# A change to a kernel

A Trainium2 kernel in raw Bass for eight cores. Each change is traced through the code before it is run; then its result is given, and at the end why.

## The inputs

From the reference program:

~~~python
kernel_name = 'mk_vit_tower_postln_d1_tok_img1024_r4_9bffa8'
~~~

The reference program's inputs, by name, type and shape, before any split over the cores:

~~~text
x: float32 [32, 3, 256, 256]
L0_tok_scharr: float32 [2, 1, 3, 3]
L0_attn_qkv_w: float32 [768, 256]
L0_attn_qkv_b: float32 [768]
L0_attn_proj_w: float32 [256, 256]
L0_attn_proj_b: float32 [256]
L0_ffn_router_weight: float32 [16, 256]
L0_ffn_e_bias: float32 [16]
L0_ffn_gate_w: float32 [16, 128, 256]
L0_ffn_up_w: float32 [16, 128, 256]
L0_ffn_down_w: float32 [16, 256, 128]
L0_ffn_sh_gate_w: float32 [256, 256]
L0_ffn_sh_up_w: float32 [256, 256]
L0_ffn_sh_down_w: float32 [256, 256]
~~~

## The kernel

This version passes the check below. Parts that the changes do not touch are left out, as marked.

~~~python
import concourse.bass as bass
from concourse import mybir
from contextlib import ExitStack
F32 = mybir.dt.float32
F32R = mybir.dt.float32r
BF16 = mybir.dt.bfloat16
ALU = mybir.AluOpType
ACT = mybir.ActivationFunctionType
AXX = mybir.AxisListType.X
AXY = mybir.AxisListType.XY
RMAX = bass.bass_isa.ReduceOp.max
P = 128
B = 32
# ... lines 14 to 16 left out
T = B * N
H, D = 16, 16
G, J = 4, 4
E, I = 16, 128
# ... lines 21 to 24 left out
OWN = B // NCORES
# ... lines 26 to 35 left out
DIRECT = [*range(OWN), B - 2, B - 1]
LATER = [n for n in range(B) if n not in DIRECT]
BATCHES = [LATER[8 * b:8 * b + 8] for b in range(4)]
# ... lines 39 to 54 left out
def quant_scalars(dve, link, mx, nmn, scale, inv, tmp, rest, done=None):
# ... lines 56 to 58 left out
    link(nc.vector.reciprocal(inv, scale))
# ... lines 60 to 63 left out
    link(nc.vector.reciprocal(rest, rest))
# ... lines 65 to 70 left out
def build(nc, x, scharr, qkv_w, qkv_b, qkv_b_col, proj_w, proj_b_col, router_t, e_bias, gate_t, up_t, down_t, out):
    hs = nc.dram_tensor("edges_scratch", (P, KC, OWN * N), F32).ap()
    qkv_s = nc.dram_tensor("qkv_scratch", (B, P, 6, N), F32).ap()
    ws = nc.dram_tensor("expert_weights_scratch", (OCH, E, CH), F32).ap()
    with ExitStack() as whole:
# ... lines 76 to 85 left out
        omx = keep("attn_max", [P, 2 * len(DIRECT) + len(BATCHES)])
        omn = keep("attn_min", [P, 2 * len(DIRECT) + len(BATCHES)])
# ... lines 88 to 99 left out
        rden_of, most_of, least_of = (k_place[2].bitcast(F32)[:, 512 * (t + 1):512 * (t + 2)] for t in range(3))
# ... lines 101 to 113 left out
        with ExitStack() as ab:
# ... lines 115 to 117 left out
            cmax = sb("cmax", [P, KC, B])
# ... lines 119 to 122 left out
            with ExitStack() as st:
# ... lines 124 to 156 left out
                HALF = B // 2
                with nc.Block() as block:
# ... lines 159 to 187 left out
                    def _(pool):
# ... lines 189 to 201 left out
                        nc.gpsimd.affine_select(out=own[:, :, :], in_=own[:, :, :], compare_op=ALU.is_ge, fill=0.0, base=0,
                                                pattern=[[-D, 2], [-32, J]], channel_multiplier=1).then_inc(s_mask, 1)
                        pool.wait_ge(s_mask, 2)
                        nc.gpsimd.affine_select(out=own[:, :, :], in_=own[:, :, :], compare_op=ALU.is_ge, fill=0.0, base=D - 1,
                                                pattern=[[D, 2], [32, J]], channel_multiplier=-1).then_inc(s_mask, 1)
# ... lines 207 to 210 left out
                        for r in range(3):
                            nc.gpsimd.memset(V[r][:, :, :, D:D + 1], 1.0)
                            nc.gpsimd.memset(V[r][:, :, :, D + 1:32], 0.0)
# ... lines 214 to 230 left out
                    def _(act):
# ... lines 232 to 241 left out
                        def high(i, a):
                            act.wait_ge(s_gray[a], i + 1)
                            act.wait_ge(s_conv[2 * a + 1], i)
                            nc.scalar.copy(gh[a][:, :, :], gray[a][:, :, :]).then_inc(s_gh[a], 1)
                        act.wait_ge(s_zero, 1)
                        for a in range(2):
                            nc.scalar.copy(gray[a][:, :, 0:C + 2:C + 1], diag[:, 0:2, 0:2]).then_inc(s_border, 1)
# ... lines 249 to 256 left out
                        nc.scalar.copy(bh[:, :, :, :], band[:, :, :, :]).then_inc(s_bh, 1)
# ... lines 258 to 379 left out
            with ExitStack() as st:
# ... lines 381 to 403 left out
                w_parts = [(k, wT[:, k, :], slice(0, 4 * P)) for k in range(KC)]
                w_parts += [(k, wT[:, 2, 2 * P * k:2 * P * k + 2 * P], slice(4 * P, 6 * P)) for k in range(KC)]
                with nc.Block() as block:
# ... lines 407 to 449 left out
                    def _(act):
                        act.wait_ge(s_cs, 2)
                        for k, ps, cols in w_parts:
                            nc.scalar.activation(whi[:, k, cols], ps, ACT.Copy, scale=csc[:, k:k + 1]).then_inc(s_wh, 1)
# ... lines 454 to 482 left out
                    def _(dve):
# ... lines 484 to 487 left out
                        nc.vector.reciprocal(cinv[:, :], csc[:, :]).then_inc(s_cs, 1)
# ... lines 489 to 492 left out
                        for q, (k, ps, cols) in enumerate(w_parts):
                            dve.wait_ge(s_wh, q + 1)
                            nc.vector.scalar_tensor_tensor(wlo[:, k, cols], ps, csc[:, k:k + 1], whi[:, k, cols].bitcast(F32),
# ... lines 496 to 530 left out
                    @block.gpsimd
                    def _(pool):
                        def excess(n, q):
                            o = over[n % 2][:, q, :, :]
                            first, second = (qk[n % QB][:, :, 2 * q + u, :] for u in range(2))
                            if n > 0:
                                pool.wait_ge(s_mm, 4 * (n - 1) + 2 * q + (2 if n < NCH - 1 else 0))
                            pool.wait_ge(s_qk, 4 * n + 2 * q + 2)
                            nc.gpsimd.tensor_tensor(o, first, second, ALU.subtract).then_inc(s_dif, 1)
                            pool.wait_ge(s_dif, 2 * n + q + 1)
                            nc.gpsimd.tensor_scalar(o, o, BIG, 0.0, ALU.min, ALU.max).then_inc(s_over, 1)
                        pool.wait_ge(s_cs, 2)
                        nc.gpsimd.tensor_scalar(xa[:, 0, :], hT[:, 0, 0:CH], cinv[:, 0:1], MAGIC, ALU.mult, ALU.add).then_inc(s_xa, 2)
                        pool.wait_ge(s_xa, 2)
                        nc.gpsimd.tensor_scalar(xr[0][:, 0, :], xa[:, 0, :], 1.0, -MAGIC, ALU.mult, ALU.add).then_inc(s_xr, 1)
                        for n in range(NCH):
                            for q in range(2):
                                excess(n, q)
                    @block.sync
                    def _(sp):
                        for n in range(NCH):
                            a = n % 2
                            sp.wait_ge(s_qk, 4 * n + 4)
                            sp.dma_start(qkv_s[2 * n:2 * n + 2, :, 0:4, :].rearrange("i p m t -> p i m t"), qk[n % QB][:, :, :, :]).then_inc(s_qst[n % QB], 16)
                            sp.wait_ge(s_vt, 2 * n + 2)
                            sp.dma_start(qkv_s[2 * n:2 * n + 2, :, 4:6, :].rearrange("i p t c -> p i t c"),
                                         vt[a][:, :, :].rearrange("p (i t) c -> p i t c", i=2)).then_inc(s_vst[a], 16)
                            if n == 2:
                                sp.wait_ge(s_qst[0], 16)
                                sp.wait_ge(s_vst[0], 16)
                                load(sp, 0)
                                load(sp, 1)
        lows = (("gate", [P, KC, NE, I]), ("up", [P, KC, NE, I]), ("down", [P, NE, C]), ("router", [P, KC, E]))
        with ExitStack() as place:
            graw, uraw, draw, rraw = (place.enter_context(nc.sbuf_tensor(f"{n}_raw", shape, F32)) for n, shape in lows)
        glo, ulo, dlo, rlo = (keep(f"{n}_lo", shape, F32R) for n, shape in lows)
        ghi, uhi, dhi, rhi = (keep(f"{n}_hi", shape, F32R) for n, shape in lows)
        def flat(t):
            if len(t.shape) == 4:
                return t[:, :, :, :].rearrange("p a e i -> p (a e i)")
            return t[:, :, :].rearrange("p a b -> p (a b)")
        s_sl, s_whi, s_ws = sem("ffn_staged"), sem("split_hi"), sem("expert_weights_stored")
        PIECES = 4
        HP = KC * NE * I // PIECES
        pieces = [(rraw, rhi, rlo, router_t, slice(0, KC * E))]
        for q in range(PIECES):
            for raw_, hi, lo, dram in ((graw, ghi, glo, gate_t), (uraw, uhi, ulo, up_t), (draw, dhi, dlo, down_t)):
                pieces.append((raw_, hi, lo, dram, slice(q * HP, q * HP + HP)))
        LOAD_FROM, SPLIT_FROM = 2, 6
        with ExitStack() as at:
            def sb(name, shape, dt=F32):
                return at.enter_context(nc.sbuf_tensor(name, shape, dt))
            def ps(name, shape, dt=F32):
                return at.enter_context(nc.psum_tensor(name, shape, dt))
            exta = sb("qkv_ext_all", [P, 2, 3])
            qinv, qrest, qtmp = (sb(n, [P, 3]) for n in ("qkv_inv", "qkv_rest", "qkv_tmp"))
            esc = sb("exp_scale", [P, 1])
            Q = [sb(f"Q{r}", [P, G, N], BF16) for r in range(3)]
            qT = [sb(f"qT{r}", [P, G, N], BF16) for r in range(3)]
            nm = [sb(f"neg_max{a}", [P, 2, H]) for a in range(2)]
            other = sb("attn_other", [P, 2, C])
            pr_ = [sb(f"probs{a}", [P, J, 2, N]) for a in range(2)]
            ot = [sb(f"ot{a}", [P, 2, N]) for a in range(2)]
            rden = [sb(f"rden{a}", [P, 2 * 2 * J]) for a in range(2)]
            pS = [ps(f"pS{a}", [P, 2, N]) for a in range(2)]
            pST = [ps(f"pST{a}", [P, 2, 2, N]) for a in range(2)]
            pO = ps("pO", [P, 2, N])
            pM = ps("pM", [P, 512])
            zT = pM[:, :].bitcast(BF16).rearrange("p (g q) -> p g q", g=G)
            s_ext, s_all, s_inv, s_qsc = (sem(n) for n in ("ext_ready", "ext_reduced", "qkv_inverses", "qkv_scales"))
            s_extT, s_rows = sem("ext_T"), sem("ext_rows_ready")
            ext_row, ext_rows = ot[0][0:6, 0, 0:1], ot[0][0:6, 1, 0:P]
            s_kr, s_k0 = sem("first_k_rounded"), sem("first_K_written")
            s_rnd, s_ki, s_qq, s_vq = (sem(n) for n in ("qkv_rounded", "k_int", "q_int", "v_int"))
            LEAD = 16
            WARM = 2
            s_only = [sem(f"single_heads_placed{r}") for r in range(2)]
            s_batch = sem("batch_scaled")
            s_S, s_red, s_hi, s_m, s_z, s_qT = (sem(n) for n in ("S_done", "S_reduced", "max_high", "max_parts", "max_T", "qT_ready"))
            s_st, s_exp, s_pv, s_ot, s_r, s_nc, s_norm = (sem(n) for n in (
# ... lines 611 to 616 stand in the diff
                @block.sync
                def _(sp):
                    def room(n):
                        sp.wait_ge(s_qq, 2 * (n - 2) + 2)
                        if n == 2:
                            sp.wait_ge(s_k0, 2)
                        else:
                            sp.wait_ge(s_ki, 2 * (n - 2))
                        sp.wait_ge(s_vq, n - 1)
                    for a in range(3):
                        sp.wait_ge(s_qst[a], 16 * len(range(a, NCH, 3)))
                    for a in range(2):
                        sp.wait_ge(s_vst[a], 16 * (NCH // 2))
                    def place(n):
                        sp.wait_ge(s_qq, 2 * n + 2)
                        if n >= 2:
                            sp.wait_ge(s_S, 16 * (n - 1))
                        for j in Q_only:
                            sp.dma_start(Q_only[j][n % 2][32 * j:32 * j + 32, :, :], Q[n % 3][32 * j:32 * j + 32, :, :]).then_inc(s_only[n % 2], 16)
                    for n in range(B):
                        place(n)
                        if n + 2 < B:
                            room(n + 2)
                            load(sp, n + 2)
                        k = n - LOAD_FROM
                        if 0 <= k < len(pieces):
                            raw_, _, _, dram, cols = pieces[k]
                            sp.dma_start(flat(raw_)[:, cols], flat(dram)[:, cols]).then_inc(s_sl, 16)
                @block.gpsimd
                def _(pool):
                    pool.wait_ge(s_inv, 1)
                    def rounds(n, parts):
                        r = n % 2
                        pool.wait_ge(s_ld[r], 16 * (n // 2 + 1))
                        for t in parts:
                            nc.gpsimd.tensor_scalar(raw[r][:, 2 * t:2 * t + 2, :], raw[r][:, 2 * t:2 * t + 2, :],
                                                    qinv[:, t:t + 1], MAGIC, ALU.mult, ALU.add).then_inc(s_rnd, 1)
                    def q_ints(n):
                        if n >= 3:
                            pool.wait_ge(s_st, 8 * (n - 2))
                        for gm in range(2):
                            nc.gpsimd.tensor_scalar(Q[n % 3][:, gm::2, :], raw[n % 2][:, 0:2, :], own1[:, gm:gm + 1], ownm[:, gm:gm + 1],
                                                    ALU.mult, ALU.add).then_inc(s_qq, 1)
                    def k_ints(n):
                        if n >= 3:
                            pool.wait_ge(s_st, 8 * (n - 2))
                        for gm in range(2):
                            nc.gpsimd.tensor_scalar(K[n % 3][:, gm::2, :], raw[n % 2][:, 2:4, :], own1[:, gm:gm + 1], kone[:, gm:gm + 1],
                                                    ALU.mult, ALU.add).then_inc(s_ki, 1)
                    def v_ints(n):
                        if n >= 3:
                            pool.wait_ge(s_pv, 4 * (n - 2))
                        nc.gpsimd.tensor_scalar(V[n % 3][:, :, :, 0:D], raw[n % 2][:, 4:6, :].rearrange("p t (h d) -> p t h d", d=D),
                                                1.0, -MAGIC, ALU.mult, ALU.add).then_inc(s_vq, 1)
                    parts_at = Tm[:, :, :, :].rearrange("p q g c -> p (q g c)").rearrange("p (a x) -> p a x", x=2 * P)[:, :, D:D + 2 * (P - D)]
                    parts_at = parts_at.rearrange("p a (s x) -> p a s x", s=2)
                    def part_of(k, m):
                        return parts_at[:, m::2, :, k:k + 32 * (J - 1) + 1:32]
                    def max_parts(n, m):
                        maxima = nm[n % 2][:, :, 8 * m:8 * m + 8].rearrange("p q (s j) -> p q s j", s=2)
                        pool.wait_ge(s_red, 16 * n + 8 * m + 8)
                        if n > 0:
                            pool.wait_ge(s_z, 2 * (n - 1) + m + 1)
                        nc.gpsimd.tensor_scalar(part_of(0, m), maxima, 1.0, 0.0, ALU.mult, ALU.add).then_inc(s_hi, 1)
                        pool.wait_ge(s_hi, 2 * n + m + 1)
                        nc.gpsimd.tensor_tensor(part_of(1, m), maxima, part_of(0, m), ALU.subtract).then_inc(s_m, 1)
# ... lines 683 to 688 stand in the diff
                    pool.wait_ge(s_rnd, 1)
                    q_ints(0)
                    rounds(1, (1,))
                    pool.wait_ge(s_rnd, 2)
                    k_ints(1)
                    rounds(0, (2,))
                    pool.wait_ge(s_rnd, 3)
                    v_ints(0)
                    rounds(1, (0,))
                    max_parts(0, 0)
                    pool.wait_ge(s_rnd, 4)
                    q_ints(1)
                    rounds(1, (2,))
                    pool.wait_ge(s_rnd, 5)
                    v_ints(1)
                    rounds(2, range(3))
                    for n in range(B):
                        max_parts(n, 1)
                        if n + 2 < B:
                            pool.wait_ge(s_rnd, 3 * n + 8)
                            k_ints(n + 2)
                            q_ints(n + 2)
                            v_ints(n + 2)
                        if n + 3 < B:
                            rounds(n + 3, (0,))
                        if n + 1 < B:
                            max_parts(n + 1, 0)
                        if n + 3 < B:
                            rounds(n + 3, (1, 2))
                        for b in range(len(BATCHES)):
                            if n == BATCHES[b][-1] + 2:
                                scale_batch(b)
                        k = n - SPLIT_FROM
                        if 0 <= k < len(pieces):
                            raw_, hi, lo, _, cols = pieces[k]
                            pool.wait_ge(s_whi, k + 1)
                            nc.gpsimd.tensor_tensor(flat(lo)[:, cols], flat(raw_)[:, cols], flat(hi).bitcast(F32)[:, cols],
                                                    ALU.subtract)
                @block.tensor
                def _(pe):
                    def S_room(n, c):
                        if c == 0:
                            if n == 0:
                                pe.wait_ge(s_k0, 2)
                            else:
                                pe.wait_ge(s_ki, 2 * n)
                            pe.wait_ge(s_qq, 2 * n + 2)
                        if 16 * n + c >= 2:
                            pe.wait_ge(s_red, 16 * n + c - 1)
                    def S_half(n, c, qt):
                        r, g, j = n % 3, c // J, head_of(c)
                        rows = slice(32 * j, 32 * j + 32)
                        return nc.tensor.matmul(pS[c % 2][:, qt, :], Q[r][rows, g, qt * P:qt * P + P], K[r][rows, g, :],
                                                start=True, stop=True)
                    def busy(c):
                        keep_clock(nc, 1, pS[c % 2][:, :, 0:160], identb, pint[:, :, 0:160])
                    def S(n, c):
                        S_room(n, c)
                        if n < WARM:
                            busy(c)
                        S_half(n, c, 0)
                        S_half(n, c, 1).then_inc(s_S, 1)
                    def S_full(n, c):
                        S_room(n, c)
                        pe.wait_ge(s_only[n % 2], 32 * (n // 2 + 1))
                        if n < WARM:
                            busy(c)
                        for qt in range(2):
                            last = nc.tensor.matmul(pS[c % 2][:, qt, :], Q_only[head_of(c)][n % 2][:, c // J, qt * P:qt * P + P], K[n % 3][:, c // J, :],
                                                    start=True, stop=True)
                        last.then_inc(s_S, 1)
                    def Z(n, m):
# ... lines 761 to 766 stand in the diff
                            for qt in range(2):
                                last = nc.tensor.transpose(zT[:, g, qt * P:qt * P + P], Tm[:, qt, g, :], identb[:, :])
                        last.then_inc(s_z, 1)
                    def ST_room(n, g, h2):
                        if g % 2 == 0 and h2 == 0:
                            pe.wait_ge(s_qT, 2 * n + g // 2 + 1)
                        if 8 * n + 2 * g + h2 >= 2:
                            pe.wait_ge(s_exp, 8 * n + 2 * g + h2 - 1)
                    def ST_part(n, g, h2, kt, j):
                        r, rows = n % 3, slice(32 * (2 * h2 + j), 32 * (2 * h2 + j) + 32)
                        return nc.tensor.matmul(pST[h2][:, j, kt, :], K[r][rows, g, kt * P:kt * P + P], qT[r][rows, g, :],
                                                start=True, stop=True)
                    def ST(n, g, h2):
                        ST_room(n, g, h2)
                        for kt in range(2):
                            for j in range(2):
                                last = ST_part(n, g, h2, kt, j)
                        last.then_inc(s_st, 1)
                    def S_and_ST(ahead, c, n, g, h2):
                        S_room(ahead, c)
                        if n < WARM:
                            busy(c)
                        S_half(ahead, c, 0)
                        ST_room(n, g, h2)
                        for j in range(2):
                            ST_part(n, g, h2, 0, j)
                        S_half(ahead, c, 1).then_inc(s_S, 1)
                        for j in range(2):
                            last = ST_part(n, g, h2, 1, j)
                        last.then_inc(s_st, 1)
                    def PV(n, g, kt):
                        r = n % 3
                        if kt == 0:
                            if g == 0:
                                pe.wait_ge(s_vq, n + 1)
                            pe.wait_ge(s_exp, 8 * n + 2 * g + 2)
                            if g % 2 == 0:
                                pe.wait_ge(s_ot, 2 * n + g // 2)
                        for j in range(J):
                            last = nc.tensor.matmul(pO[32 * j:32 * j + 32, g % 2, :], V[r][:, kt, 8 * (g // 2) + 2 * j + g % 2, :],
                                                    pr_[g % 2][:, j, kt, :], start=(kt == 0), stop=(kt == 1))
                        if kt == 1:
                            last.then_inc(s_pv, 1)
                    def R(n, h):
                        pe.wait_ge(s_ot, 2 * n + h + 1)
                        pe.wait_ge(s_qT, min(2 * n + h + 3, 2 * B))
                        if n == B - 1:
                            pe.wait_ge(s_norm, 2 * n + h)
                        for qt in range(2):
                            for g in range(2):
                                c = (qt * 2 + g) * P
                                last = nc.tensor.transpose(pM[:, c:c + P], ot[h][:, g, qt * P:qt * P + P], ident[:, :])
                        last.then_inc(s_r, 1)
                    pe.wait_ge(s_ext, 2)
                    nc.tensor.transpose(pM[0:6, 0:P], ext[:, :, :].rearrange("p e t -> p (e t)"), ident[:, :]).then_inc(s_extT, 1)
                    keep_clock(nc, 2, pST[0][:, 0, :, :], identb, pint[:, :, :])
                    pe.wait_ge(s_rows, 2)
                    nc.tensor.transpose(pM[:, 0:6], ext_rows, ident[0:6, 0:6]).then_inc(s_all, 1)
                    keep_clock(nc, 18, pST[0][:, 0, :, :], identb, pint[:, :, :])
                    order = [0, 1, 2, 3, 4, 6, 5] + list(range(7, 16))
                    for c in range(LEAD):
                        if c >= 6 and HEADS[c] in Q_only:
                            S_full(0, c)
                            continue
                        S(0, c)
                        keep_clock(nc, 2 if c < 6 else 1, pST[c % 2][:, 0, :, 0:160], identb, pint[:, :, 0:160])
                        if c == 12:
                            Z(0, 0)
                    for n in range(B):
                        for slot in range(16):
                            ahead, c = n + (slot + LEAD) // 16, (slot + LEAD) % 16
                            k = order[slot]
                            if k % 2 == 0:
                                if ahead < B:
                                    S_and_ST(ahead, c, n, k // 4, k // 2 % 2)
                                else:
                                    ST(n, k // 4, k // 2 % 2)
                            elif ahead < B:
                                S_full(ahead, c)
                            if k % 2 == 1 and k > 3:
                                PV(n, k // 4 - 1, k // 2 % 2)
                            elif k % 2 == 1 and n > 0:
                                PV(n - 1, 3, k // 2)
                            elif k % 2 == 1:
# ... lines 851 to 859 stand in the diff
                    PV(B - 1, 3, 0)
                    PV(B - 1, 3, 1)
                    R(B - 1, 1)
# ... lines 863 to 870 stand in the diff
                            nc.scalar.activation(pr_[g % 2][:, 2 * h2:2 * h2 + 2, :, :], pST[h2][:, :, :, :], ACT.Exp,
                                                 scale=esc[:, 0:1]).then_inc(s_exp, 1)
                    def evac(n, h):
                        act.wait_ge(s_pv, 4 * n + 2 * h + 2)
                        if n > 0:
                            act.wait_ge(s_r, 2 * n + h - 1)
                        nc.scalar.copy(ot[h][:, :, :], pO[:, :, :]).then_inc(s_ot, 1)
                    act.wait_ge(s_kr, 1)
                    nc.scalar.activation(K[0][:, 1::2, :], raw[0][:, 2:4, :], ACT.Identity, bias=kone[:, 1:2],
# ... lines 880 to 890 stand in the diff
                            raw_, hi, _, _, cols = pieces[k]
                            act.wait_ge(s_sl, 16 * (k + 1))
                            nc.scalar.copy(flat(hi)[:, cols], flat(raw_)[:, cols]).then_inc(s_whi, 1)
                        exps(n, 3)
                    evac(B - 1, 1)
                @block.vector
                def _(dve):
                    link = linker(dve)
                    for e, parts_ in enumerate((mx, nmn)):
                        last = nc.vector.tensor_reduce(ext[:, e, :], parts_[:, :, :].rearrange("p (t u) n -> p t (u n)", u=2), AXX, ALU.max)
                        last.then_inc(s_ext, 1)
                    dve.wait_ge(s_extT, 1)
                    nc.vector.reduce_max(ext_row, pM[0:6, 0:P], AXX).then_inc(s_rows, 1)
                    dve.wait_ge(s_rows, 1)
                    nc.vector.tensor_copy(ext_rows, ext_row.broadcast_to([6, P])).then_inc(s_rows, 1)
                    dve.wait_ge(s_all, 1)
                    link(nc.vector.tensor_copy(exta[:, :, :].rearrange("p e t -> p (e t)"), pM[:, 0:6]))
                    quant_scalars(dve, link, exta[:, 0, :], exta[:, 1, :], qsc[:, :], qinv[:, :], qtmp[:, :], qrest[:, :], s_inv)
                    dve.wait_ge(s_inv, 1)
                    dve.wait_ge(s_ld[0], 16)
                    nc.vector.tensor_scalar(raw[0][:, 2:4, :], raw[0][:, 2:4, :], qinv[:, 1:2], MAGIC, ALU.mult, ALU.add).then_inc(s_kr, 1)
                    dve.wait_ge(s_kr, 1)
                    nc.vector.tensor_scalar(K[0][:, 0::2, :], raw[0][:, 2:4, :], own1[:, 0:1], kone[:, 0:1],
                                            ALU.mult, ALU.add).then_inc(s_k0, 1)
                    nc.vector.scalar_tensor_tensor(esc[:, :], qsc[:, 0:1], D ** -0.5, qsc[:, 1:2], ALU.mult, ALU.mult).then_inc(s_qsc, 1)
                    def reduce(n, c):
                        h = J * (c // J) + head_of(c)
                        dve.wait_ge(s_S, 16 * n + c + 1)
                        if n >= 2 and c % 8 == 0:
                            dve.wait_ge(s_m, 2 * (n - 2) + c // 8 + 1)
                        nc.vector.tensor_reduce(nm[n % 2][:, :, h], pS[c % 2][:, :, :], AXX, ALU.max, negate=True).then_inc(s_red, 1)
                    def addq(n, m):
                        gs = slice(2 * m, 2 * m + 2)
                        dve.wait_ge(s_z, 2 * n + m + 1)
                        if n >= 3:
# ... lines 926 to 938 stand in the diff
                        out_ = attn_of(n)[:, :, P * h:P * h + P].rearrange("p t (u d) -> p t u d", d=D)
                        nc.vector.tensor_tensor_reduce(out_, src[:, :, 0:D].rearrange("p (t u) d -> p t u d", t=2),
                                                       rden[h][:, :].rearrange("p (t u) -> p t u", t=2).unsqueeze(3).broadcast_to([P, 2, 8, D]),
                                                       1.0, -BIG, ALU.mult, ALU.max, omx[:, k:k + 1]).then_inc(s_norm, 1)
                    def minimum(n, h):
                        dve.wait_ge(s_norm, 2 * n + h + 1)
# ... lines 945 to 959 stand in the diff
                        if c == 13:
                            addq(0, 0)
                    for n in range(B):
                        for slot in range(16):
                            if n + 1 < B:
# ... lines 965 to 988 stand in the diff
                        norm(B - 1, h)
                        minimum(B - 1, h)
                    linked(link)
        with ExitStack() as ff:
            def sb(name, shape, dt=F32):
                return ff.enter_context(nc.sbuf_tensor(name, shape, dt))
            def ps(name, shape, dt=F32):
                return ff.enter_context(nc.psum_tensor(name, shape, dt))
            eb = sb("e_bias_all", [P, E])
            oext, oexta = sb("attn_ext", [P, 2]), sb("attn_ext_all", [P, 2])
            osc, oinv, orest, otmp = (sb(n, [P, 1]) for n in ("attn_scale", "attn_inv", "attn_rest", "attn_tmp"))
            psc = sb("proj_scale_all", [P, KC])
            spread = [sb(f"weight_of_expert{a}", [P, CH]) for a in range(2)]
            lower4 = sb("lower4", [P, 4, 4])
            v_place = [V[r][:, :, :, :].rearrange("p t h d -> p (t h d)") for r in range(3)]
            edges_own = k_place[0].bitcast(F32).rearrange("p (k t) -> p k t", k=KC)
            yo, x1T = (k_place[1].bitcast(F32)[:, a * NT * C:(a + 1) * NT * C] for a in range(2))
            yo, x1T = yo.rearrange("p (t c) -> p t c", t=NT), x1T.rearrange("p (k t) -> p k t", k=KC)
            sl, sc_ = ([k_place[2].bitcast(F32)[:, a * CH:(a + 1) * CH] for a in r] for r in ((0, 1), (2, 3)))
            xh = [sb(f"h1T_hi{a}", [P, KC, CH], F32R) for a in range(2)]
            xl = [sb(f"h1T_lo{a}", [P, KC, CH], F32R) for a in range(2)]
            h1 = [v_place[a].rearrange("p (t c) -> p t c", t=NT) for a in range(2)]
            ys = v_place[2].rearrange("p (t c) -> p t c", t=NT)
            raw_place = [raw[r][:, :, :].rearrange("p a n -> p (a n)") for r in range(2)]
            oqT = raw_place[0][:, NT * E * E:].bitcast(BF16).rearrange("p (k t) -> p k t", k=KC)
            prod = [raw_place[1][:, a * CH:(a + 1) * CH] for a in range(2)]
            cT = raw_place[1][0:E, 2 * CH:3 * CH]
            oq = Tm[:, :, :, :].rearrange("p q g c -> p (q g c)").rearrange("p (t c) -> p t c", t=NT)
            st6, mv, rs = sb("ln_stats", [P, NT, 6]), sb("ln_mv", [P, NT, 2]), sb("ln_rstd", [P, NT])
            st6b, mvb, rsb = sb("ln2_stats", [P, NT, 6]), sb("ln2_mv", [P, NT, 2]), sb("ln2_rstd", [P, NT])
            sg, scb = (sb(n, [P, NT, E]) for n in ("scores", "scores_biased"))
            msk, picked = sb("scores_masked", [P, NT, E + 4]), sb("scores_picked", [P, NT, E + 4])
            top8 = sb("top_scores", [P, NT, 8])
            pmx, pmn = sb("pair_max", [P, 16, 2]), sb("pair_min", [P, 16, 2])
            g1, g2, g3, gsum, grank, gsel = (sb(n, [P, NT * 4]) for n in ("g1", "g2", "g3", "gsum", "grank", "gsel"))
            cmp4, cmp4b = sb("cmp4", [P, NT, 4, 4]), sb("cmp4b", [P, NT, 4, 4])
            comb = sb("combine", [P, NT, E])
            wsum = sb("weight_sum", [P, NT])
            mhalf = sb("minus_half", [P, NT])
            ph = [sb(f"prod_hi{a}", [P, CH], F32R) for a in range(3)]
            pl = [sb(f"prod_lo{a}", [P, CH], F32R) for a in range(3)]
            pG = [ps(f"pG{a}", [P, CH]) for a in range(2)]
            pU = [ps(f"pU{a}", [P, CH]) for a in range(2)]
            pI = ps("pI", [P, CH])
            pA = [ps(f"pA{a}", [P, 2, C]) for a in range(2)]
            pX = ps("pX", [P, CH])
            pXb = pX[:, :].bitcast(BF16)
            ORDER = list(range(E, NE)) + list(range(E))
            SHARED = NE - E
            FIRST = 2
            def attn_T_at(n, k):
                return pG[k][:, :].bitcast(BF16)[:, 0:CH] if n == 0 else pXb[:, k * CH:k * CH + CH]
            def proj_at(n, k):
                return pU[k][:, :] if n == 0 else pX[:, :]
            def tokens_at(n, h):
                return pA[h][:, :, :] if n == 0 else pX[:, :].rearrange("p (t c) -> p t c", t=2)
            def channels_at(n, k):
                return pG[k][:, :] if n == 0 else pX[:, :]
            s_own, s_eb, s_base = sem("own_edges_loaded"), sem("e_bias_loaded"), sem("edges_with_bias")
            s_ext2, s_osc, s_psc, s_cst = (sem(n) for n in ("attn_ext_ready", "attn_scales", "proj_scales", "ffn_consts"))
            s_spread = [sem(f"weights_spread{a}") for a in range(2)]
            s_extT2, s_rows2, s_all2 = (sem(n) for n in ("attn_ext_T", "attn_ext_rows", "attn_ext_reduced"))
            ext_row2, ext_rows2 = yo[0:2, 0, 0:1], yo[0:2, 1, 0:P]
            (s_oy, s_oq, s_oT, s_oTs, s_pj, s_x1, s_xn, s_mv, s_rs, s_h1, s_hT, s_xh, s_xl) = (sem(n) for n in (
                "attn_rounded", "attn_int_ready", "attn_T_done", "attn_T_ready", "proj_done", "x1_ready",
                "x1_transposed", "ln_mv_ready", "ln_rstd_ready", "h1_ready", "h1_transposed", "h1T_high", "h1T_low"))
            s_oy0, s_oq0, s_oTs0 = sem("attn_rounded_first"), sem("attn_int_first"), sem("attn_T_first")
            (s_rt, s_sig, s_cb, s_cT, s_cTs, s_route) = (sem(n) for n in (
                "router_done", "scores_ready", "combine_ready", "combine_T_done", "combine_T_ready", "route_chain"))
            (s_G, s_U, s_silu, s_t1, s_prod, s_dn, s_dn0, s_y2, s_mv2, s_rs2, s_yo, s_bn, s_bn2) = (sem(n) for n in (
                "gate_done", "up_done", "silu_ready", "silu_combined", "prod_ready", "down_done", "half_done", "y_ready",
                "ln2_mv_ready", "ln2_rstd_ready", "out_ready", "ln_chain", "ln2_chain"))
            s_out = [sem(f"out_stored{h}") for h in range(2)]
            s_ph, s_plo = sem("prod_hi_ready"), sem("prod_lo_ready")
            s_pw, s_pw2 = sem("power_chain"), sem("power2_chain")
            HT = NT // 2
            with nc.Block() as block:
                @block.sync
                def _(sp):
                    sp.dma_start(edges_own[:, :, :], hs).then_inc(s_own, 16)
# ... lines 1069 to 1091 left out
                def _(pool):
# ... lines 1093 to 1107 left out
                    def quant(n):
                        tiles = slice(n * NT, n * NT + NT)
# ... lines 1110 to 1148 left out
                def _(act):
                    act.wait_ge(s_oT, 1)
                    nc.scalar.copy(oqT[:, 0, :], attn_T_at(0, 0)).then_inc(s_oTs0, 1)
                    def evacT(n):
                        act.wait_ge(s_oT, n + 1)
                        act.wait_ge(s_pj, n * KC)
                        nc.scalar.copy(oqT[:, :, :], pXb.rearrange("p (k t) -> p k t", k=KC)).then_inc(s_oTs, 1)
                    def x_high(n, k):
                        act.wait_ge(s_hT, n * KC + k + 1)
                        nc.scalar.copy(xh[n % 2][:, k, :], channels_at(n, k)).then_inc(s_xh, 1)
# ... lines 1159 to 1166 left out
                    def high(q):
# ... lines 1168 to 1170 left out
                        nc.scalar.copy(ph[q % 3][:, :], prod[q % 2][:, :]).then_inc(s_ph, 1)
# ... lines 1172 to 1315 left out
                def _(dve):
# ... lines 1317 to 1388 left out
                    def weights(n, c):
# ... lines 1390 to 1393 left out
                        c(nc.vector.reciprocal(wsum[:, :], wsum[:, :]))
# ... lines 1395 to 1434 left out
                    for n in range(OCH):
                        for i in range(NE):
                            q = n * NE + i
                            dve.wait_ge(s_silu, q + 1)
                            src = sl[q % 2]
                            if i >= SHARED:
# ... lines 1441 to 1449 left out
                                src = sc_[q % 2]
# ... lines 1451 to 1453 left out
                            nc.vector.tensor_tensor(prod[q % 2][:, :], src[:, :], pU[q % 2][:, :], ALU.mult).then_inc(s_prod, 1)
# ... lines 1455 to 1493 left out
def kernel(**inputs):
# ... lines 1495 to 1503 left out
    arrays = {
        "x": np.ascontiguousarray(a["x"].reshape(B, 3, 2, P, C).transpose(0, 3, 1, 2, 4)),
# ... lines 1506 to 1523 left out
~~~

## The check

Each version is built for the chip and then run in the instruction-level simulator with its race detector on. The run must end, and the outputs must be finite and agree with the reference within bounds. A version can fail by a data race, a semaphore race, a deadlock, NaN or inf, wrong values, a read of memory that it has not written, or a refusal by the build. The simulator fills memory that was never written with NaN and refuses most reads of bytes that still belong to an earlier tile.

## Change 1, to the kernel above

~~~diff
--- before.py
+++ after.py
@@ -611,6 +611,9 @@
                 "ST_done", "exp_done", "PV_done", "ot_ready", "R_done", "norm_chain", "norm_done"))
             def head_of(c):
                 return HEADS[c]
+            def cols_of(n, h):
+                k = 32 * (LATER.index(n) % 16) + 16 * h
+                return slice(k, k + 16)
             def attn_of(n):
                 return attn_own[:, 2 * n:2 * n + 2, :] if n < OWN else other[:, :, :]
             with nc.Block() as block:
@@ -683,6 +686,7 @@
                     def scale_batch(b):
                         cols = slice(256 * (b % 2), 256 * (b % 2) + 32 * len(BATCHES[b]))
                         pool.wait_ge(s_norm, 2 * BATCHES[b][-1] + 2)
+                        pool.wait_ge(s_batch, 3 * b + 1)
                         nc.gpsimd.tensor_tensor(most_of[:, cols], most_of[:, cols], rden_of[:, cols], ALU.mult).then_inc(s_batch, 1)
                         nc.gpsimd.tensor_tensor(least_of[:, cols], least_of[:, cols], rden_of[:, cols], ALU.mult).then_inc(s_batch, 1)
                     rounds(0, (0,))
@@ -761,6 +765,7 @@
                         pe.wait_ge(s_m, 2 * n + m + 1)
                         if 2 * n + m >= 3:
                             pe.wait_ge(s_norm, 2 * n + m - 2)
+                            pe.wait_ge(s_nc, 2 * n + m - 2)
                         if 2 * n + m == 2:
                             pe.wait_ge(s_qT, 1)
                         for g in (2 * m, 2 * m + 1):
@@ -851,9 +856,9 @@
                                 keep_clock(nc, 2, pO[:, :, :], identb, pint[:, :, :])
                             if slot in (0, 8) and n > 0:
                                 R(n - 1, slot // 8)
-                            if slot == 4:
+                            if slot == 5:
                                 Z(n, 1)
-                            if slot == 12 and n + 1 < B:
+                            if slot == 13 and n + 1 < B:
                                 Z(n + 1, 0)
                             if slot == 14 and n == B - 1:
                                 R(n, 0)
@@ -863,8 +868,15 @@
                     keep_clock(nc, 10, pST[0][:, 0, :, :], identb, pint[:, :, :])
                 @block.scalar
                 def _(act):
-                    def exps(n, g):
-                        for h2 in range(2):
+                    src = pM[:, :].rearrange("p (u e) -> p u e", e=32)
+                    def sums(n, h):
+                        act.wait_ge(s_r, 2 * n + h + 1)
+                        k = LATER.index(n)
+                        if k >= 16 and k % 8 == 0:
+                            act.wait_ge(s_batch, 3 * (k // 8 - 1))
+                        nc.scalar.copy(rden_of[:, cols_of(n, h)], src[:, :, D]).then_inc(s_nc, 1)
+                    def exps(n, g, halves=range(2)):
+                        for h2 in halves:
                             act.wait_ge(s_st, 8 * n + 2 * g + h2 + 1)
                             if 4 * n + g >= 2:
                                 act.wait_ge(s_pv, 4 * n + g - 1)
@@ -880,11 +892,17 @@
                                          scale=own1[:, 1:2]).then_inc(s_k0, 1)
                     act.wait_ge(s_qsc, 1)
                     for n in range(B):
-                        exps(n, 0)
+                        exps(n, 0, (0,))
+                        if n - 1 in LATER:
+                            sums(n - 1, 0)
+                        exps(n, 0, (1,))
                         if n > 0:
                             evac(n - 1, 1)
                         exps(n, 1)
-                        exps(n, 2)
+                        exps(n, 2, (0,))
+                        if n - 1 in LATER:
+                            sums(n - 1, 1)
+                        exps(n, 2, (1,))
                         evac(n, 0)
                         k = n - SPLIT_FROM
                         if 0 <= k < len(pieces):
@@ -926,13 +944,13 @@
                             dve.wait_ge(s_st, 8 * (n - 2))
                         nc.vector.tensor_tensor(qT[n % 3][:, gs, :], zT[:, gs, :], Q[n % 3][:, gs, :], ALU.add).then_inc(s_qT, 1)
                     src = pM[:, :].rearrange("p (u e) -> p u e", e=32)
-                    def cols_of(n, h):
-                        k = 32 * (LATER.index(n) % 16) + 16 * h
-                        return slice(k, k + 16)
                     def denominators(n, h):
                         dve.wait_ge(s_r, 2 * n + h + 1)
-                        o = rden[h][:, :] if n in DIRECT else rden_of[:, cols_of(n, h)]
-                        nc.vector.reciprocal(o, src[:, :, D]).then_inc(s_nc, 1)
+                        nc.vector.reciprocal(rden[h][:, :], src[:, :, D]).then_inc(s_nc, 1)
+                    def inverted(b):
+                        cols = slice(256 * (b % 2), 256 * (b % 2) + 32 * len(BATCHES[b]))
+                        dve.wait_ge(s_nc, 2 * BATCHES[b][-1] + 2)
+                        nc.vector.reciprocal(rden_of[:, cols], rden_of[:, cols]).then_inc(s_batch, 1)
                     def norm(n, h):
                         dve.wait_ge(s_nc, 2 * n + h + 1)
                         k = 2 * DIRECT.index(n) + h
@@ -945,15 +963,16 @@
                         k = 2 * DIRECT.index(n) + h
                         nc.vector.tensor_reduce(omn[:, k:k + 1], attn_of(n)[:, :, P * h:P * h + P], AXY, ALU.min)
                     def most(n, h):
+                        dve.wait_ge(s_nc, 2 * n + h + 1)
                         nc.vector.reduce_max(most_of[:, cols_of(n, h)], src[:, :, 0:D], AXX)
                     def least(n, h):
                         nc.vector.tensor_reduce(least_of[:, cols_of(n, h)], src[:, :, 0:D], AXX, ALU.min).then_inc(s_norm, 1)
                     def extremes(b):
                         cols = slice(256 * (b % 2), 256 * (b % 2) + 32 * len(BATCHES[b]))
                         k = 2 * len(DIRECT) + b
-                        dve.wait_ge(s_batch, 2 * b + 1)
+                        dve.wait_ge(s_batch, 3 * b + 2)
                         nc.vector.reduce_max(omx[:, k:k + 1], most_of[:, cols], AXX)
-                        dve.wait_ge(s_batch, 2 * b + 2)
+                        dve.wait_ge(s_batch, 3 * b + 3)
                         nc.vector.tensor_reduce(omn[:, k:k + 1], least_of[:, cols], AXX, ALU.min)
                     for c in range(LEAD):
                         reduce(0, c)
@@ -965,24 +984,28 @@
                                 reduce(n + 1, slot)
                             if n > 0:
                                 h = slot // 8
-                                if slot in (1, 9):
-                                    denominators(n - 1, h)
-                                    if n - 1 in DIRECT:
+                                if n - 1 in DIRECT:
+                                    if slot in (1, 9):
+                                        denominators(n - 1, h)
                                         norm(n - 1, h)
-                                    else:
+                                    if slot in (2, 10):
+                                        minimum(n - 1, h)
+                                else:
+                                    if slot in (2, 10):
                                         most(n - 1, h)
-                                if slot in (2, 10):
-                                    if n - 1 in DIRECT:
-                                        minimum(n - 1, h)
-                                    else:
+                                    if slot in (3, 11):
                                         least(n - 1, h)
-                            if slot == 5:
+                            if slot == 3:
+                                for b in range(len(BATCHES)):
+                                    if n == BATCHES[b][-1] + 2:
+                                        inverted(b)
+                            if slot == 6:
                                 addq(n, 1)
                             if slot == 6:
                                 for b in range(len(BATCHES)):
                                     if n == BATCHES[b][-1] + 3 or n == B - 1 == BATCHES[b][-1] + 2:
                                         extremes(b)
-                            if slot == 13 and n + 1 < B:
+                            if slot == 14 and n + 1 < B:
                                 addq(n + 1, 0)
                     for h in range(2):
                         denominators(B - 1, h)
~~~

### Trace

1. Hunks in order.
- `cols_of` moves to the outer scope.
- `scale_batch` gains `pool.wait_ge(s_batch, 3 * b + 1)`.
- `Z` gains a wait on `s_nc` beside `s_norm`.
- `Z(n, 1)` moves from slot 4 to 5, `Z(n + 1, 0)` from 12 to 13.
- ACT gets `sums`, reading column D of each 32 in `pM` into `rden_of` and incrementing `s_nc`. `exps` takes a `halves` argument.
- The ACT loop places `sums(n - 1, 0)` and `sums(n - 1, 1)` inside `exps(n, 0)` and `exps(n, 2)`.
- DVE `denominators` writes only `rden[h]`. `inverted(b)` is new and increments `s_batch`.
- `most` waits on `s_nc`, and `extremes` waits become 3b+2 and 3b+3.
- DVE slots: `most` 2/10, `least` 3/11, `inverted` 3, `addq` 6 and 14.

2. Constants. `OWN = B // NCORES` is 4 on eight cores, so DIRECT is 0..3, 30, 31 and LATER is 4..29. BATCHES are 4..11, 12..19, 20..27 and 28..29. For batch 0, `cols_of` yields k = 0, 16, ..., 240, sixteen wide, which fills 0..255. Batch 1 fills 256..511, batch 2 takes 0..255 again, and batch 3 takes 256..319. `inverted` uses 32 × the batch length, so it touches exactly columns that `sums` wrote.

3. Operands of `sums`. `src[:, :, D]` is [P, 16] fp32 in PSUM, and the output is [P, 16] fp32 in SBUF. ScalarE may read PSUM, so this is legal. The DVE reciprocal is in place on SBUF fp32, one input, also legal. `src` is defined in the scalar block as well as in the DVE block; `cols_of` is visible to both.

4. Can ACT and DVE read bank `pM` together? The Trainium skill's PSUM page counts read against read on one bank as a collision. For n = 4, h = 0, `sums(4, 0)` waits for `s_r` 9. `R(4, 0)` waited for `s_qT` 11, which is `addq(5, 0)`, so earlier `zT` reads are over. `most(4, 0)` waits for `s_nc` 9, so it starts after `sums` completes, and `least` follows on the same queue. The next DVE read of `pM` is `addq(5, 1)`, behind `s_z` 12. For DIRECT n only DVE reads. No overlap exists.

5. Can PE overwrite `pM` under the ACT read? The PE order in iteration n is R(n-1,0) at slot 0, Z(n,1) at 5, R(n-1,1) at 8, Z(n+1,0) at 13. For n = 5, Z(5,1) waits for `s_norm` 9 and `s_nc` 9: `least(4,0)` and `sums(4,0)`. Z(6,0) waits for 10 and 10: the h = 1 pair. R(4,1) comes behind Z(5,1) and waits for `s_qT` 12. At n = 31, R(31,0) waits for `s_norm` 62, and (30,1) is DVE work. Every write is fenced.

6. At the start, Z(0,1) and Z(1,0) carry no `s_norm` wait. Z(0,1) at slot 5 follows ST(0,0,0), whose room waited for `s_qT` 1. Z(1,0) at slot 13 follows ST(0,2,0) at slot 8, which waited for `s_qT` 2. Both earlier `addq` reads are complete.

7. `s_nc` now has two incrementing engines: can counts mix? From 3 to 4, `norm(3,1)` on DVE waits for `s_nc` 8 before `addq(5,0)`; that leads by `s_qT` to R(4,0) and then to `sums(4,0)`. So 8 precedes 9. From 29 to 30, `denominators(30,0)` at DVE n = 31 follows `most(29,1)`, which waited for 60. Increments are totally ordered at both handovers, and within a stretch one in-order engine makes them.

8. `s_batch` has DVE giving 3b+1, then Pool 3b+2 and 3b+3. Could `inverted(b)` land before Pool ends b-1? `extremes(b-1)` waits for 3b on DVE. For b = 1: extremes(0) at n = 14, inverted(1) at 21. For b = 2: 22 and 29. For b = 3: extremes(2) at n = 30 slot 6, inverted(3) at n = 31 slot 3. Each is in program order behind the wait, so every threshold has one meaning.

9. Reuse of `rden_of`. n = 20 has k = 16, so `sums` waits for `s_batch` 3, meaning batch 0 is scaled and its reads done. n = 28 has k = 24 and waits for 6, batch 1 scaled. `inverted(2)` at DVE n = 29 works on 0..255 while `sums(28, ...)` writes from 256: disjoint. `most_of` reuse at n = 20 comes on DVE after extremes(0), and at n = 28 after extremes(1). `scale_batch(b)` reads after 3b+1, hence after the reciprocal; `inverted` reads after `s_nc` 2·last+2, hence after both halves of the last image.

10. Deadlock, middle trip n, first half. ACT `exps(n,0,(0,))` needs `s_st` 8n+1 (PE slot 0) and `s_pv` 4n-1 (previous slot 15). `sums(n-1,0)` needs R(n-1,0), also slot 0, whose `s_ot` 2n-1 came from the previous trip. PE slot 4 needs `s_exp` 8n+1, ahead of `sums`; slot 5 needs 8n+2, after `sums`, whose input already exists. Z(n,1) needs `least(n-1,0)` at DVE slot 3, which needs scores only through slot 3. `addq(n,1)` at DVE slot 6 follows reduce slot 6. ST(n,2,0) at PE slot 8 then finds `s_qT` 2n+2. No loop.

11. Second half. PE slot 8 needs `s_exp` 8n+3, which ACT gives in `exps(n,1)`, ahead of the second `sums`. `exps(n,2,(0,))` needs `s_st` 8n+5 from slot 8 and `s_pv` 4n+1 from slot 7. `sums(n-1,1)` needs R(n-1,1) in slot 8, whose `s_ot` 2n is `evac(n-1,1)`, earlier on ACT. Z(n+1,0) at 13 needs `least(n-1,1)` at DVE 11. PV(n,2,0) at slot 13 needs `s_exp` 8n+6 and `evac(n,0)`, both fed by slots up to 11. `addq(n+1,0)` at DVE 14 precedes the next slot 0. It all advances.

12. Batch waits. Pool reaches `scale_batch(0)` at n = 13 after `max_parts(14,0)`, which already needs DVE slot 7, beyond `inverted(0)` at slot 3. At n = 31, `inverted(3)` at slot 3 precedes `extremes(3)` at slot 6, and from other engines Pool needs only `s_red` 512, `s_z` 62, `s_norm` 60 and `s_batch` 10. `addq(31,1)` stands before `extremes(3)` and needs Z(31,1), which needs `s_nc` and `s_norm` 61 from DVE slot 1. This too ends.

13. Values. Maxima and minima are taken unscaled, then multiplied by reciprocals of the same sums at the same columns; the arithmetic is unchanged. The `k_place` layout is in left-out lines, but the region is the one used before, now also written by ACT.

14. Weighing: no fault was found. The riskiest new access is the ACT read of `pM` beside PE and DVE; it is closed by `pe.wait_ge(s_nc, 2 * n + m - 2)` and by the `s_nc` wait in `most`. The forecast is a pass.

Verdict before the run: it passes the check (chance of passing: 91 in 100).

### Result

The version passed the check. It also gave the right result on a Trainium2 chip.

## Why change 1 passed

A near version failed with a data race:

~~~text
PsumBankConflict: PSUM bank conflict (core 0): DVE READ(pM) and the earlier Activation READ(pM) both use PSUM bank 7, partitions 0-31, and nothing orders them: the earlier instruction is Activation instruction #302 and engine DVE is only synchronized with Activation instructions through #299.
Prior Instruction I-10397 : ACT TensorCopy wait:S[R_done]>=9 out=[dt.float32@K2_set+512:[[2048, 128], [1, 16]]] in=[dt.float32@pM_set+16:[[512, 128], [32, 16]]]  update:S[norm_chain]++1
Current Instruction I-11657 : DVE TensorReduce wait:S[R_done]>=9 out=[dt.float32@K2_set+1024:[[2048, 128], [1, 16]]] in=[dt.float32@pM_set:[[512, 128], [32, 16], [1, 16]]] op=AluOpType.max axis=AxisListType.X 
~~~

From that version to this one (the hunks that bear on the fault; 4 others are left out):

~~~diff
--- before.py
+++ after.py
@@ -964,5 +964,5 @@
                         nc.vector.tensor_reduce(omn[:, k:k + 1], attn_of(n)[:, :, P * h:P * h + P], AXY, ALU.min)
                     def most(n, h):
-                        dve.wait_ge(s_r, 2 * n + h + 1)
+                        dve.wait_ge(s_nc, 2 * n + h + 1)
                         nc.vector.reduce_max(most_of[:, cols_of(n, h)], src[:, :, 0:D], AXX)
                     def least(n, h):
~~~

The easiest place to break was the `pM` bank. `sums` now reads column D on ACT while `most` and `least` read columns 0 to D-1 on DVE. The Trainium skill's PSUM page counts two engines reading one bank and quadrant at once as a collision, even at disjoint columns.

The near version's `most` used `dve.wait_ge(s_r, 2 * n + h + 1)`. For image 4, half 0, that is 9, the same count that releases `sums`. The message shows both instructions with `R_done>=9` on bank 7: ACT #302 copies out of `pM` and DVE reduces from it, with DVE synchronized only through #299.

This version has `dve.wait_ge(s_nc, 2 * n + h + 1)`. `s_nc` 9 is the increment carried by that very ACT copy, so `most(4, 0)` starts after it completes, and `least` follows on DVE.

PE waits for both counts before overwriting the bank; since `most` now waits for `s_nc`, the `s_norm` count from `least` already implies the matching `s_nc` count. `Z(5, 1)` waits for `s_norm` 9 and `s_nc` 9, and `R(4, 1)` is issued after it.

That two reads may not overlap is the skill page's rule; the message applies it to this pair.

The trace in hindsight. The forecast was right. Step 4 decided it: it named the read against read on `pM` and closed it with the `s_nc` wait in `most`, the line that the near version lacks. Step 5 closed the PE overwrite. The pass agrees with steps 10 to 12 that nothing deadlocks and with steps 7 and 8 that the shared `s_nc` and `s_batch` counts stay ordered. Step 13 rested partly on the left-out layout of `k_place`; the correct result in both runs removes that doubt.

To carry over. Check too that the next TensorE write waits for both.
